# A change to a kernel

A Trainium2 kernel in raw Bass. Each change is traced through the code before it is run; then its result is given, and at the end why.

## The inputs

From the reference program:

~~~python
kernel_name = 'mk_decoder_preln_d1_seqx_r8_22faf7'
~~~

The reference program's inputs, by name, type and shape:

~~~text
x: float32 [32, 64, 256]
ctx_2048: float32 [32, 64, 256]
mask_BxSx4224_bf0: bool [32, 64, 528]
L0_attn_W_xy: float32 [512, 256]
L0_attn_ig_w: float32 [16, 16, 16]
L0_attn_ig_b: float32 [16, 16]
L0_attn_ag_w: float32 [16, 16, 16]
L0_attn_ag_b: float32 [16, 16]
L0_attn_a_param: float32 [256]
L0_attn_conv_w: float32 [4, 256]
L0_attn_conv_b: float32 [256]
L0_attn_W_resid: float32 [256, 256]
L0_xattn_wq: float32 [256, 256]
L0_xattn_wk: float32 [256, 256]
L0_xattn_wv: float32 [256, 256]
L0_xattn_wo: float32 [256, 256]
L0_ffn_Wg: float32 [8, 256, 256]
L0_ffn_Wu: float32 [8, 256, 256]
L0_ffn_Wd: float32 [8, 256, 256]
L0_ffn_Wr: float32 [256, 8]
L0_ffn_temperature: float32 [1]
~~~

## The kernel

This version passes the check below. Parts that the changes do not touch are left out, as marked.

~~~python
from contextlib import ExitStack
import concourse.bass as bass
from concourse import mybir
ALU = mybir.AluOpType
ACT = mybir.ActivationFunctionType
AX = mybir.AxisListType
F32 = mybir.dt.float32
F32R = mybir.dt.float32r
P = 128
SEQ = 64
D = 256
C = D // P
BLK = 512
TPB = BLK // P
SPB = BLK // SEQ
CW = 4
PADDED = SEQ + CW - 1
SCALE = 1.0 / 16.0
EPS = 1e-5
GOLDEN_CENTER = 0.36787944117144233
GOLDEN_LOWER = 0.21231792754821915
GOLDEN_UPPER = 0.5
ATANH_TERMS = 9
class Tally:
    def __init__(self, sem, per_block, base=0):
        self.sem, self.per_block, self.base = sem, per_block, base
    def start(self, eng):
        eng.sem_inc(self.sem, self.base)
    def at(self, b, k):
        return b * self.per_block + (k + self.base)
    def before(self, b):
        return self.at(b, 0)
def decoder_kernel(nc, x, ctx, ctx_t, w_xy_d, w_qko_d, w_stage1, w_stage2, channel_vecs, w_experts, temperature, out):
    tokens = x.shape[0]
    NB = tokens // BLK
    NT = tokens // P
    E = w_experts.shape[0]
    WE = w_experts.shape[2]
    STEPS = NB
    PAIR = 2 * STEPS
    EARLY = 2
    LOOPED = 4
# ... lines 43 to 45 left out
    with ExitStack() as stack:
        def sb(name, shape, dt=F32):
            return stack.enter_context(nc.sbuf_tensor(name, shape, dt))
        def sem(name):
            return stack.enter_context(nc.semaphore(name))
        def tally(name, per_block):
            return Tally(sem(name), per_block)
        def loop_tally(name, per_step):
            return Tally(sem(name), per_step, base=1)
# ... lines 55 to 89 left out
        h_lo = sb("h_lo", [P, 2, C, BLK], F32R)
        x1t_hi, x1t_lo, x2t_hi, x2t_lo = h_hi[:, 0], h_lo[:, 0], h_hi[:, 1], h_lo[:, 1]
        xr_pad = sb("xr_pad", [P, C, SPB, PADDED])
        gelu_y = sb("gelu_y", [P, C, BLK])
        xc = sb("xc", [P, C, BLK])
        sig = sb("sig", [P, 2, C, BLK])
        gated = sb("gated", [P, C, BLK])
        a = sb("a", [P, C, BLK])
        tnh = sb("tnh", [P, C, BLK])
        mult = sb("mult", [P, C, BLK])
        h = sb("h", [P, C, BLK])
        ctxt = sb("ctxt", [P, C, BLK])
        v_ctx = sb("v_ctx", [P, TPB, D])
        qt = sb("qt", [P, C, BLK])
        knt = sb("knt", [P, C, BLK])
        v_new = sb("v_new", [P, TPB, D])
        smax = sb("smax", [P, TPB])
        ssum = sb("ssum", [P, TPB])
        sinv = sb("sinv", [P, TPB])
        probs = sb("probs", [P, TPB, 2, 2, SEQ])
        probs_t = sb("probs_t", [P, TPB, 2, P])
        ot_hi = sb("ot_hi", [P, C, BLK], F32R)
        ot_lo = sb("ot_lo", [P, C, BLK], F32R)
        x3t = sb("x3t", [P, C, BLK])
        inside, dist, zone, golden, fallback, rank = (sb(n, [P, TPB, E]) for n in (
            "inside", "dist", "zone", "golden", "fallback", "rank"))
        gsum, none_in, fsum = (sb(n, [P, TPB]) for n in ("gsum", "none_in", "fsum"))
        above, equal = (probs_t[:, n, :, :].rearrange("p m q -> p (m q)").rearrange("p (t i j) -> p t i j", t=TPB, i=E)
                        for n in range(2))
        silu_g = sig
        h_raw = [gated, a]
        banks = [stack.enter_context(nc.psum_tensor(f"bank{n}", [P, BLK], F32)) for n in range(8)]
        pT = banks[0:2]
        pA = banks[2:4]
        pB = banks[4:6]
        pS = banks[6:8]
        s_x0 = sem("x_block0_in")
        s_xrest = sem("x_rest_in")
        s_w1 = sem("w1_in")
        s_w2 = sem("w2_in")
        s_vec = sem("vec_in")
        s_out = sem("out_written")
        s_ctxt = sem("ctx_t_in")
        s_ctx = sem("ctx_rows_in")
        s_ident = sem("ident_ready")
        s_const = sem("const_ready")
        s_sp_act = sem("softplus_act")
        s_setup = sem("dve_setup")
        s_wv_hi = sem("w_v_hi_ready")
        s_wv_lo = sem("w_v_lo_ready")
# ... lines 140 to 169 left out
        o_lo = tally("o_lo", C)
        q_done = tally("q_done", C)
        q_taken = tally("q_taken", C)
        k_done = tally("k_done", C)
        k_taken = tally("k_taken", C)
        v_done = tally("v_done", 2)
        v_taken = tally("v_taken", 2)
        score_done = tally("score_done", 2)
        max_done = tally("max_done", 4)
        sub_done = tally("sub_done", 4)
        exp_done = tally("exp_done", 2)
        sum_done = tally("sum_done", 2)
        pv_done = tally("pv_done", 2)
        x2_done = tally("x2_done", TPB)
        router_done = tally("router_done", 1)
        logits_done = tally("logits_done", 1)
        route_step = tally("route_step", 25)
        route_act = tally("route_act", 3)
        split3 = tally("x3_split", 2 * C)
# ... lines 189 to 198 left out
        R_DIST, R_RANKED = 2, 13
        SETUP_STEPS = 7 + ATANH_TERMS + 4
        def gu_banks(n, f):
            if isinstance(n, int) and n < EARLY:
                return banks[2], banks[3]
            return banks[2 * f], banks[2 * f + 1]
        def down_bank(half):
            return banks[4 + half]
        block = stack.enter_context(nc.Block())
        @block.sync
        def _(sp_eng):
# ... lines 210 to 215 left out
            sp_eng.dma_start(v_ctx[:], ctx_tiles[:, 0:TPB, :]).then_inc(s_ctx, 16)
            sp_eng.wait_ge(wlo_done.sem, wlo_done.before(EXPERT0))
            sp_eng.dma_start(w_raw[:], w_experts[0]).then_inc(s_landed, 16)
            for b in range(1, NB):
                sp_eng.wait_ge(score_done.sem, score_done.before(b))
                sp_eng.dma_start(ctxt[:], ctx_t[b]).then_inc(s_ctxt, 16)
                sp_eng.wait_ge(o_done.sem, o_done.before(b))
                sp_eng.dma_start(v_ctx[:], ctx_tiles[:, TPB * b:TPB * b + TPB, :]).then_inc(s_ctx, 16)
            with sp_eng.Fori(1, E) as e:
                sp_eng.wait_ge(wlo_done.sem, wlo_done.before(EXPERT0 + e))
                sp_eng.dma_start(w_raw[:], w_experts[bass.ds(e, 1)].rearrange("o p n -> (o p) n"))\
                    .then_inc(s_landed, 16)
# ... lines 228 to 233 left out
        def _(pool):
# ... lines 235 to 241 left out
            def split_landed(landing, n, hi, lo):
                pool.wait_ge(s_landed, landing * 16 + 16)
                pool.sem_inc(pool_passed, 1)
                pool.tensor_copy(hi, w_raw[:, 0:n]).then_inc(whi_done.sem, 1)
                pool.wait_ge(whi_done.sem, whi_done.at(landing, 1))
                pool.tensor_tensor(lo, w_raw[:, 0:n], hi.bitcast(F32), ALU.subtract).then_inc(wlo_done.sem, 1)
            def split_expert(e, parity):
                split_landed(EXPERT0 + e, WE, w_hi[:, parity, :], w_lo[:, parity, :])
            def inverse_deviation(n, b):
                pool.wait_ge(ln_stats[n].sem, ln_stats[n].at(b, TPB + 2))
                pool.tensor_tensor(rstd[:, n, :], var_eps[:, n, :], exponent[:], ALU.pow).then_inc(ln_rstd[n].sem, 1)
            def input_gate(b):
                for c in range(C):
                    pool.wait_ge(conv_step.sem, conv_step.at(b, CW * (c + 1)))
                    pool.wait_ge(gate_taken.sem, gate_taken.at(b, 2 * c + 1))
                    if b > 0:
                        pool.wait_ge(scan_step.sem, scan_step.before(b))
                    pool.tensor_tensor(gated[:, c, :], xc[:, c, :], sig[:, 0, c, :], ALU.mult)\
                        .then_inc(gated_done.sem, 1)
            def split_x3(b):
                cols = slice(BLK * b, BLK * b + BLK)
                for c in range(C):
                    pool.wait_ge(t_hi[2].sem, t_hi[2].at(b, c + 1))
                    pool.tensor_copy(x3t_hi[:, c, cols], x3t[:, c, :]).then_inc(split3.sem, 1)
                for c in range(C):
                    pool.wait_ge(split3.sem, split3.at(b, c + 1))
                    pool.tensor_tensor(x3t_lo[:, c, cols], x3t[:, c, :], x3t_hi[:, c, cols].bitcast(F32),
                                       ALU.subtract).then_inc(split3.sem, 1)
            def split_h(n, parity):
                for f in range(C):
                    pool.wait_ge(hraw_done.sem, hraw_done.at(n, f + 1))
                    pool.wait_ge(hhi_done.sem, hhi_done.at(n, f + 1))
                    pool.tensor_tensor(h_lo[:, parity, f, :], h_raw[parity][:, f, :],
                                       h_hi[:, parity, f, :].bitcast(F32), ALU.subtract).then_inc(hlo_done.sem, 1)
            def next_expert(e, parity):
                pool.wait_ge(down_done.sem, down_done.at((e - 1) * STEPS - 1, 2))
                split_expert(e, parity)
            pool.memset(xr_pad[:], 0.0).then_inc(s_const, 1)
            inverse_deviation(0, 0)
            pool.memset(earlier[:], 1.0).then_inc(s_const, 1)
            pool.wait_ge(s_const, 3)
            pool.affine_select(out=earlier[:], in_=earlier[:], compare_op=ALU.is_gt, fill=0.0, base=0,
                               pattern=[[1, E], [-1, E]], channel_multiplier=0).then_inc(s_const, 1)
            pool.memset(probs[:], 0.0).then_inc(s_const, 1)
            pool.wait_ge(s_w2, 16)
            pool.tensor_copy(w_v_hi[:], w_v[:]).then_inc(s_wv_hi, 1)
            pool.wait_ge(s_wv_hi, 1)
            pool.tensor_tensor(w_v_lo[:], w_v[:], w_v_hi[:].bitcast(F32), ALU.subtract).then_inc(s_wv_lo, 1)
            split_landed(QKO, WE, w_hi[:, 1, :], w_lo[:, 1, :])
            for i in range(NB + 1):
                if i == 0:
                    inverse_deviation(0, 1)
                if i < NB:
                    input_gate(i)
                if 0 < i < NB - 1:
                    inverse_deviation(0, i + 1)
                if i == 1:
                    split_expert(0, 0)
                if i >= 2:
                    split_x3(i - 2)
                if i < NB:
                    inverse_deviation(1, i)
                if i == NB:
                    pool.wait_ge(q_done.sem, q_done.at(NB - 1, C))
                    pool.wait_ge(k_done.sem, k_done.at(NB - 1, C))
                    pool.wait_ge(pv_done.sem, pv_done.at(NB - 1, 2))
                    split_expert(1, 1)
                    split_h(0, 0)
                if i >= 1:
                    inverse_deviation(2, i - 1)
            split_h(1, 1)
            split_x3(NB - 1)
            split_h(2, 0)
            split_h(3, 1)
            with pool.Fori(0, E // 2 - 1) as pair:
                for j in range(LOOPED, LOOPED + PAIR):
                    split_h(pair * PAIR + j, j % 2)
                    if j % STEPS == 0:
                        next_expert(pair * 2 + 1 + j // STEPS, (j // STEPS + 1) % 2)
            for n in range((E - 2) * STEPS + LOOPED, E * STEPS):
                split_h(n, n % 2)
        @block.scalar
        def _(act):
            for t in (silu_done, hhi_done):
                t.start(act)
            act.dma_start(vec[:], channel_vecs).then_inc(s_vec, 16)
            act.dma_start(temp[:], temperature.partition_broadcast(P)).then_inc(s_vec, 16)
            act.dma_start(w1[:], w_stage1).then_inc(s_w1, 16)
            act.dma_start(w2[:], w_stage2).then_inc(s_w2, 16)
            act.wait_ge(s_setup, 1)
            act.activation(sp[:, 1, :], sp[:, 0, :], ACT.Exp, scale=-1.0).then_inc(s_sp_act, 1)
            act.wait_ge(s_wxy_in, 16)
            act.activation(w_xy_hi[:].rearrange("p k n -> p (k n)"), w_raw[:, 0:C * 2 * D], ACT.Copy).then_inc(s_wxy_hi, 1)
            def copy_out(b, psum, dst, ready, k, taken):
                act.wait_ge(ready.sem, ready.at(b, k + 1))
                act.activation(dst, psum, ACT.Copy).then_inc(taken.sem, 1)
            def take_t(n, b, dst):
                for c in range(C):
                    copy_out(b, pT[c][:], dst[:, c, :], t_done[n], c, t_hi[n])
            def take_x3t(b):
                if b > 0:
                    act.wait_ge(split3.sem, split3.before(b))
                take_t(2, b, x3t)
            def take_xr(b):
                act.wait_ge(s_const, 2)
                if b > 0:
                    act.wait_ge(conv_step.sem, conv_step.before(b))
                for c in range(C):
                    copy_out(b, pA[c][:].rearrange("p (s t) -> p s t", s=SPB), xr_pad[:, c, :, CW - 1:PADDED],
                             xr_done, c, xr_taken)
            def gelus(b):
                if b > 0:
                    act.wait_ge(scan_step.sem, scan_step.before(b))
                for c in range(C):
                    act.wait_ge(y_done.sem, y_done.at(b, c + 1))
                    act.activation(gelu_y[:, c, :], pA[c][:], ACT.Gelu).then_inc(y_taken.sem, 1)
            def sigmoids(b, c):
                if b > 0:
                    act.wait_ge(gated_done.sem, gated_done.before(b))
                for g in range(2):
                    act.wait_ge(gate_done.sem, gate_done.at(b, 2 * c + g + 1))
                    act.activation(sig[:, g, c, :], pA[g][:], ACT.Sigmoid,
                                   bias=vec[:, c, 5 + g:6 + g]).then_inc(gate_taken.sem, 1)
            def decays(b):
                act.wait_ge(s_setup, SETUP_STEPS)
                if b > 0:
                    act.wait_ge(scan_step.sem, scan_step.before(b))
                act.wait_ge(gate_taken.sem, gate_taken.at(b, 4))
                for c in range(C):
                    act.activation(a[:, c, :], sig[:, 1, c, :], ACT.Exp,
                                   scale=neg_decay[:, c:c + 1]).then_inc(decay_done.sem, 1)
                for c in range(C):
                    act.wait_ge(decay_done.sem, decay_done.at(b, c + 1))
                    act.activation(mult[:, c, :], a[:, c, :], ACT.Square).then_inc(square_done.sem, 1)
            def tanhs(b):
                for c in range(C):
                    act.activation(tnh[:, c, :], sig[:, 1, c, :], ACT.Tanh,
                                   scale=decay[:, c:c + 1]).then_inc(decay_done.sem, 1)
            def roots(b):
                for c in range(C):
                    act.wait_ge(multsq_done.sem, multsq_done.at(b, c + 1))
                    act.activation(mult[:, c, :], tnh[:, c, :], ACT.Sqrt).then_inc(sqrt_done.sem, 1)
            def take_v(b, n):
                copy_out(b, pB[n][:].rearrange("p (t d) -> p t d", t=2), v_new[:, 2 * n:2 * n + 2, :], v_done, n, v_taken)
            def take_o(b):
                for c in range(C):
                    copy_out(b, pS[c][:], ot_hi[:, c, :], o_done, c, o_hi)
            def exponentials(b):
                for s in range(2):
                    act.wait_ge(sub_done.sem, sub_done.at(b, 4))
                    part = probs[SEQ * s:SEQ * s + SEQ, :, :, s, :]
                    act.activation(part, part, ACT.Exp, scale=SCALE).then_inc(exp_done.sem, 1)
            def take_tp(b):
                if b >= 2:
                    act.wait_ge(route_step.sem, route_step.before(b - 1))
                for n in range(2):
                    copy_out(b, pT[n][:].rearrange("p (t k q) -> p t k q", t=2, k=2),
                             probs_t[:, 2 * n:2 * n + 2, :, :], tp_done, n, tp_taken)
            def route_sigmoid(b):
                act.wait_ge(logits_done.sem, logits_done.at(b, 1))
                act.activation(inside[:], inside[:], ACT.Sigmoid).then_inc(route_act.sem, 1)
            def route_exponentials(b):
                act.wait_ge(route_step.sem, route_step.at(b, R_DIST))
                act.activation(golden[:], dist[:], ACT.Exp, scale=-10.0).then_inc(route_act.sem, 1)
                act.activation(fallback[:], dist[:], ACT.Exp, scale=-1.0 / 0.3).then_inc(route_act.sem, 1)
            def silu(n, f, parity):
                act.wait_ge(gu_done.sem, gu_done.at(n, f + 1))
                act.activation(silu_g[:, parity, f, :], gu_banks(n, f)[0][:], ACT.Silu).then_inc(silu_done.sem, 1)
            def round_h(n, parity):
                for f in range(C):
                    act.wait_ge(hraw_done.sem, hraw_done.at(n, f + 1))
                    act.activation(h_hi[:, parity, f, :], h_raw[parity][:, f, :], ACT.Copy).then_inc(hhi_done.sem, 1)
            take_t(0, 0, x1t_hi)
            take_xr(0)
            for i in range(NB + 1):
                if i < NB:
                    sigmoids(i, 0)
                if i >= 1:
                    take_t(1, i - 1, x2t_hi)
                if i < NB:
                    sigmoids(i, 1)
                if i < NB:
                    decays(i)
                    tanhs(i)
                else:
                    silu(0, 0, 0)
                if i == 0:
# ... lines 429 to 431 left out
                if i < NB:
                    roots(i)
                    gelus(i)
                if i >= 1:
                    for n in range(C):
                        copy_out(i - 1, pB[n][:], qt[:, n, :], q_done, n, q_taken)
                if 0 < i < NB - 1:
                    take_t(0, i + 1, x1t_hi)
                if i >= 1:
                    for n in range(C):
                        copy_out(i - 1, pS[n][:], knt[:, n, :], k_done, n, k_taken)
                if i == NB:
                    take_x3t(NB - 2)
                if i >= 1:
                    take_v(i - 1, 0)
                if 2 <= i < NB:
                    route_sigmoid(i - 2)
                if i < NB - 1:
                    take_xr(i + 1)
                if i >= 1:
                    exponentials(i - 1)
                if 2 <= i < NB:
                    route_exponentials(i - 2)
                if i == NB:
                    silu(0, 1, 0)
                if i >= 1:
                    take_tp(i - 1)
                    take_v(i - 1, 1)
                if i == NB:
                    round_h(0, 0)
                if i >= 1:
                    take_o(i - 1)
            silu(1, 0, 1)
            silu(1, 1, 1)
            route_sigmoid(NB - 2)
            round_h(1, 1)
            take_x3t(NB - 1)
            route_exponentials(NB - 2)
            silu(2, 0, 0)
            silu(2, 1, 0)
            round_h(2, 0)
            silu(3, 0, 1)
            silu(3, 1, 1)
            route_sigmoid(NB - 1)
            round_h(3, 1)
            route_exponentials(NB - 1)
            with act.Fori(0, E // 2 - 1) as pair:
                for j in range(LOOPED, LOOPED + PAIR):
                    for f in range(C):
                        silu(pair * PAIR + j, f, j % 2)
                    round_h(pair * PAIR + j, j % 2)
            for n in range((E - 2) * STEPS + LOOPED, E * STEPS):
                for f in range(C):
                    silu(n, f, n % 2)
                round_h(n, n % 2)
        @block.tensor
        def _(pe):
            for t in (gu_done, down_done):
                t.start(pe)
            def product(dst, lhs, rhs, done=None):
                for k in range(C):
                    last = pe.matmul(dst, lhs(k), rhs(k), start=(k == 0), stop=(k == C - 1))
                if done is not None:
                    last.then_inc(done.sem, 1)
            def split_product(dst, lhs_hi, lhs_lo, rhs_hi, rhs_lo, done=None):
                n = 0
                for k in range(C):
                    for p, q in ((lhs_hi, rhs_hi), (lhs_hi, rhs_lo), (lhs_lo, rhs_hi)):
                        last = pe.matmul(dst, p(k), q(k), start=(n == 0), stop=(n == 3 * C - 1))
                        n += 1
                if done is not None:
                    last.then_inc(done.sem, 1)
            def transposes(n, b):
                for c in range(C):
                    for t in range(TPB):
                        if c == 0:
                            pe.wait_ge(ln_done[n].sem, ln_done[n].at(b, t + 1))
                        last = pe.transpose(pT[c][:, P * t:P * t + P], xn[n][:, t, P * c:P * c + P], ident[:])
                    last.then_inc(t_done[n].sem, 1)
# ... lines 511 to 518 left out
            def y(b):
                for n in range(C):
                    pe.wait_ge(gate_taken.sem, gate_taken.at(b, C + n + 1))
                    cols = slice(D + P * n, D + P * n + P)
                    split_product(pA[n][:], lambda k: w_xy_hi[:, k, cols], lambda k: w_xy_lo[:, k, cols],
                                  lambda k: x1t_hi[:, k, :], lambda k: x1t_lo[:, k, :], y_done)
            def gates(b, c):
                pe.wait_ge(conv_step.sem, conv_step.at(b, CW * (c + 1)))
                for g in range(2):
                    if c > 0:
                        pe.wait_ge(gate_taken.sem, gate_taken.at(b, g + 1))
                    elif b > 0:
                        pe.wait_ge(x1_done.sem, x1_done.at(b - 1, g + 1))
                    else:
                        pe.wait_ge(xr_taken.sem, xr_taken.at(b, g + 1))
                    pe.matmul(pA[g][:], w_gates[:, g, c, :], xc[:, c, :], start=True, stop=True)\
                        .then_inc(gate_done.sem, 1)
            def resid(b):
                pe.wait_ge(scan_step.sem, scan_step.at(b, 4 * C))
                for t in range(TPB):
                    if b < NB - 1:
                        pe.wait_ge(xr_taken.sem, xr_taken.at(b + 1, t // 2 + 1))
                    else:
                        pe.wait_ge(y_taken.sem, y_taken.at(b, t // 2 + 1))
                    dst = pA[t // 2][:, D * (t % 2):D * (t % 2) + D]
                    product(dst, lambda k: h[:, k, P * t:P * t + P], lambda k: w_resid[:, k, :],
                            resid_done if t % 2 else None)
            def queries(b):
                pe.wait_ge(t_lo[1].sem, t_lo[1].at(b, C))
                if b > 0:
                    pe.wait_ge(v_taken.sem, v_taken.before(b))
                for n in range(C):
                    cols = slice(P * n, P * n + P)
                    split_product(pB[n][:], lambda k: w_q_hi[:, k, cols], lambda k: w_q_lo[:, k, cols],
                                  lambda k: x2t_hi[:, k, :], lambda k: x2t_lo[:, k, :], q_done)
            def keys(b):
                if b > 0:
                    pe.wait_ge(x2_done.sem, x2_done.before(b))
                    pe.wait_ge(logits_done.sem, logits_done.before(min(b, NB - 2)))
                for n in range(C):
                    cols = slice(P * n, P * n + P)
                    split_product(pS[n][:], lambda k: w_k_hi[:, k, cols], lambda k: w_k_lo[:, k, cols],
                                  lambda k: x2t_hi[:, k, :], lambda k: x2t_lo[:, k, :], k_done)
            def values(b, n):
                pe.wait_ge(q_taken.sem, q_taken.at(b, n + 1))
                for u in range(2):
                    tile = slice(P * (2 * n + u), P * (2 * n + u) + P)
                    split_product(pB[n][:, D * u:D * u + D], lambda k: x2t_hi[:, k, tile], lambda k: x2t_lo[:, k, tile],
                                  lambda k: w_v_hi[:, k, :], lambda k: w_v_lo[:, k, :], v_done if u else None)
            def scores(b):
                pe.wait_ge(s_ctxt, 16 * b + 16)
                pe.wait_ge(q_taken.sem, q_taken.at(b, C))
                pe.wait_ge(k_taken.sem, k_taken.at(b, C))
                for t in range(TPB):
                    pair = slice(P * t, P * t + P)
                    for m, key in enumerate((ctxt, knt)):
                        at = D * (t % 2) + P * m
                        for k in range(C):
                            last = pe.matmul(pS[t // 2][:, at:at + P], qt[:, k, pair], key[:, k, pair],
                                             start=(k == 0), stop=(k == C - 1))
                    if t % 2:
                        last.then_inc(score_done.sem, 1)
            def probs_transpose(b):
                pe.wait_ge(exp_done.sem, exp_done.at(b, 2))
                for t in range(TPB):
                    for m in range(2):
                        at = D * (t % 2) + P * m
                        last = pe.transpose(pT[t // 2][:, at:at + P],
                                            probs[:, t, m, :, :].rearrange("p s k -> p (s k)"), ident[:])
                    if t % 2:
                        last.then_inc(tp_done.sem, 1)
            def attend(b):
                pe.wait_ge(s_ctx, 16 * b + 16)
                pe.wait_ge(sub_done.sem, sub_done.at(b, 4))
                pe.wait_ge(v_taken.sem, v_taken.at(b, 2))
                if b == NB - 1:
                    pe.wait_ge(logits_done.sem, logits_done.at(NB - 2, 1))
                for c in range(C):
                    for t in range(TPB):
                        if c == 0:
                            pe.wait_ge(tp_taken.sem, tp_taken.at(b, t // 2 + 1))
                        for m, v in enumerate((v_ctx, v_new)):
                            last = pe.matmul(pS[c][:, P * t:P * t + P], v[:, t, P * c:P * c + P], probs_t[:, t, m, :],
                                             start=(m == 0), stop=(m == 1))
                    last.then_inc(o_done.sem, 1)
            def project(b):
                pe.wait_ge(o_lo.sem, o_lo.at(b, C))
                for t in range(TPB):
                    tile = slice(P * t, P * t + P)
                    split_product(pS[t // 2][:, D * (t % 2):D * (t % 2) + D], lambda k: ot_hi[:, k, tile],
                                  lambda k: ot_lo[:, k, tile], lambda k: w_o_hi[:, k, :], lambda k: w_o_lo[:, k, :],
                                  pv_done if t % 2 else None)
            def router(b):
                pe.wait_ge(t_hi[2].sem, t_hi[2].at(b, C))
                if b == NB - 2:
                    pe.wait_ge(sub_done.sem, sub_done.at(NB - 1, 4))
                else:
                    pe.wait_ge(x2_done.sem, x2_done.at(b, TPB))
                for t in range(TPB):
                    product(pS[0][:, E * t:E * t + E], lambda k: x3t[:, k, P * t:P * t + P], lambda k: w_r[:, k, :],
                            router_done if t == TPB - 1 else None)
            def gate_up(n, j, f):
                par, cols = (j // STEPS) % 2, slice(BLK * (j % STEPS), BLK * (j % STEPS) + BLK)
                for which in range(2):
                    def at(k):
                        start = (which * C + k) * D + P * f
                        return slice(start, start + P)
                    split_product(gu_banks(n, f)[which][:], lambda k: w_hi[:, par, at(k)], lambda k: w_lo[:, par, at(k)],
                                  lambda k: x3t_hi[:, k, cols], lambda k: x3t_lo[:, k, cols],
                                  gu_done if which else None)
            def gate_ups(n, j):
                for f in range(C):
                    pe.wait_ge(hraw_done.sem, hraw_done.at(n - 1, f + 1))
                    gate_up(n, j, f)
            def down(n, j):
                par = (j // STEPS) % 2
                pe.wait_ge(acc_done.sem, acc_done.before(n))
                pe.wait_ge(hlo_done.sem, hlo_done.at(n, C))
                for t in range(TPB):
                    def rows(f):
                        start = (2 * C + f) * D
                        return slice(start, start + D)
                    tile = slice(P * t, P * t + P)
                    split_product(down_bank(t // 2)[:, D * (t % 2):D * (t % 2) + D],
                                  lambda f: h_hi[:, j % 2, f, tile], lambda f: h_lo[:, j % 2, f, tile],
                                  lambda f: w_hi[:, par, rows(f)], lambda f: w_lo[:, par, rows(f)],
                                  down_done if t % 2 else None)
            pe.wait_ge(s_ident, 2)
            transposes(0, 0)
            pe.wait_ge(s_wxy_lo, 1)
            xr(0)
            pe.wait_ge(s_w1, 16)
            gates(0, 0)
            for i in range(NB + 1):
                if i >= 1:
                    transposes(1, i - 1)
                if i < NB:
                    gates(i, 1)
                if i < NB:
                    y(i)
                if 2 <= i < NB:
                    pe.wait_ge(t_lo[1].sem, t_lo[1].at(i - 1, C))
                    transposes(2, i - 2)
                if i == 1:
                    pe.wait_ge(wlo_done.sem, wlo_done.at(QKO, 1))
                    pe.wait_ge(s_wv_lo, 1)
                if i >= 1:
                    queries(i - 1)
                if 2 <= i < NB:
                    router(i - 2)
                if i < NB - 1:
                    transposes(0, i + 1)
                if i >= 1:
                    keys(i - 1)
                if i == NB:
                    transposes(2, NB - 2)
                if i >= 1:
                    values(i - 1, 0)
                    scores(i - 1)
                if i < NB - 1:
                    xr(i + 1)
                if i < NB:
                    resid(i)
                else:
                    pe.wait_ge(hraw_done.sem, hraw_done.at(0, 1))
                    gate_up(0, 0, 1)
                    router(NB - 2)
                if i >= 1:
                    probs_transpose(i - 1)
                    values(i - 1, 1)
                    attend(i - 1)
                if i < NB - 1:
                    gates(i + 1, 0)
                elif i == NB - 1:
                    pe.wait_ge(wlo_done.sem, wlo_done.at(EXPERT0, 1))
                    pe.wait_ge(x1_done.sem, x1_done.at(NB - 1, 2))
                    gate_up(0, 0, 0)
                else:
                    pe.wait_ge(hraw_done.sem, hraw_done.at(0, C))
                    gate_up(1, 1, 0)
                if i >= 1:
                    project(i - 1)
            down(0, 0)
            pe.wait_ge(hraw_done.sem, hraw_done.at(1, 1))
            gate_up(1, 1, 1)
            transposes(2, NB - 1)
            router(NB - 1)
            gate_ups(2, 2)
            down(1, 1)
            pe.wait_ge(split3.sem, split3.at(NB - 1, 2 * C))
            gate_ups(3, 3)
            down(2, 2)
            with pe.Fori(0, E // 2 - 1) as pair:
                for j in range(LOOPED, LOOPED + PAIR):
                    if j % STEPS == 0:
                        pe.wait_ge(wlo_done.sem, wlo_done.at(pair * 2 + (EXPERT0 + j // STEPS), 1))
                    gate_ups(pair * PAIR + j, j)
                    down(pair * PAIR + (j - 1), j - 1)
            for n in range((E - 2) * STEPS + LOOPED, E * STEPS + 1):
                if n < E * STEPS:
                    if n % STEPS == 0:
                        pe.wait_ge(wlo_done.sem, wlo_done.at(EXPERT0 + n // STEPS, 1))
# ... lines 721 to 723 left out
        def _(dve):
            for t in (hraw_done, acc_done):
                t.start(dve)
            def layernorm(n, b):
                if b > 0:
                    dve.wait_ge(t_done[n].sem, t_done[n].before(b))
                if n:
                    dve.wait_ge((x1_done, x2_done)[n - 1].sem, (x1_done, x2_done)[n - 1].at(b, (2, TPB)[n - 1]))
                for t in range(TPB):
                    dve.bn_stats(stats[:, n, t, :], x_all[:, TPB * b + t, :]).then_inc(ln_stats[n].sem, 1)
                for t in range(TPB):
                    dve.wait_ge(ln_stats[n].sem, ln_stats[n].at(b, t + 1))
                    ins = dve.bn_aggr(mv[:, n, t, :], stats[:, n, t, :])
                ins.then_inc(ln_stats[n].sem, 1)
                dve.wait_ge(ln_stats[n].sem, ln_stats[n].at(b, TPB + 1))
                dve.tensor_scalar(var_eps[:, n, :], mv[:, n, :, 1], EPS, None, ALU.add).then_inc(ln_stats[n].sem, 1)
            def normalize(n, b):
                dve.wait_ge(ln_rstd[n].sem, ln_rstd[n].at(b, 1))
                for t in range(TPB):
                    dve.tensor_scalar(xn[n][:, t, :], x_all[:, TPB * b + t, :], mv[:, n, t, 0:1], rstd[:, n, t:t + 1],
                                      ALU.subtract, ALU.mult).then_inc(ln_done[n].sem, 1)
            def rest_of_t(n, b, hi, lo):
                for c in range(C):
                    dve.wait_ge(t_hi[n].sem, t_hi[n].at(b, c + 1))
                    dve.tensor_tensor(lo[:, c, :], pT[c][:], hi[:, c, :].bitcast(F32), ALU.subtract)\
                        .then_inc(t_lo[n].sem, 1)
            def conv(b):
                if b > 0:
                    dve.wait_ge(gate_done.sem, gate_done.before(b))
                if b > 0:
                    dve.wait_ge(gated_done.sem, gated_done.before(b))
                for c in range(C):
                    dve.wait_ge(xr_taken.sem, xr_taken.at(b, c + 1))
                    view = xc[:, c, :].rearrange("p (s t) -> p s t", s=SPB)
                    for i in range(CW):
                        src = xr_pad[:, c, :, i:i + SEQ]
                        if i == 0:
                            ins = dve.tensor_scalar(view, src, vec[:, c, 0:1], vec[:, c, 4:5], ALU.mult, ALU.add)
                        else:
                            dve.wait_ge(conv_step.sem, conv_step.at(b, CW * c + i))
                            ins = dve.scalar_tensor_tensor(out=view, in0=src, scalar=vec[:, c, i:i + 1], in1=view,
                                                           op0=ALU.mult, op1=ALU.add)
                        ins.then_inc(conv_step.sem, 1)
            def multiplier_squared(b):
                for c in range(C):
                    dve.wait_ge(square_done.sem, square_done.at(b, c + 1))
                    dve.wait_ge(decay_done.sem, decay_done.at(b, C + c + 1))
                    dve.scalar_tensor_tensor(out=tnh[:, c, :], in0=mult[:, c, :], scalar=1.0, in1=tnh[:, c, :],
                                             op0=ALU.add, op1=ALU.mult).then_inc(multsq_done.sem, 1)
            def scan(b):
                if b > 0:
                    dve.wait_ge(resid_done.sem, resid_done.before(b))
                for c in range(C):
                    dve.wait_ge(square_done.sem, square_done.at(b, c + 1))
                    dve.memset(a[:, c, :].rearrange("p (s t) -> p s t", s=SPB)[:, :, 0:1], 0.0)\
                        .then_inc(scan_step.sem, 1)
                    dve.wait_ge(sqrt_done.sem, sqrt_done.at(b, c + 1))
                    dve.wait_ge(gated_done.sem, gated_done.at(b, c + 1))
                    dve.tensor_tensor(h[:, c, :], gated[:, c, :], mult[:, c, :], ALU.mult).then_inc(scan_step.sem, 1)
                    dve.wait_ge(scan_step.sem, scan_step.at(b, 4 * c + 2))
                    dve.tensor_tensor_scan(h[:, c, :], a[:, c, :], h[:, c, :], 0.0, ALU.mult, ALU.add)\
                        .then_inc(scan_step.sem, 1)
                    dve.wait_ge(scan_step.sem, scan_step.at(b, 4 * c + 3))
                    dve.wait_ge(y_taken.sem, y_taken.at(b, c + 1))
                    dve.tensor_tensor(h[:, c, :], h[:, c, :], gelu_y[:, c, :], ALU.mult).then_inc(scan_step.sem, 1)
            def x1(b):
                for n in range(2):
                    dve.wait_ge(resid_done.sem, resid_done.at(b, n + 1))
                    tiles = x_all[:, TPB * b + 2 * n:TPB * b + 2 * n + 2, :]
                    dve.tensor_tensor(tiles, pA[n][:].rearrange("p (t d) -> p t d", t=2), tiles, ALU.add)\
                        .then_inc(x1_done.sem, 1)
            def softmax_shift(b):
                def own(n, s):
                    return pS[n][SEQ * s:SEQ * s + SEQ, :].rearrange("p (t m s k) -> p t m s k", t=2, m=2, s=2)[:, :, :, s, :]
                for n in range(2):
                    dve.wait_ge(score_done.sem, score_done.at(b, n + 1))
                    for s in range(2):
                        dve.tensor_reduce(smax[SEQ * s:SEQ * s + SEQ, 2 * n:2 * n + 2], own(n, s), AX.XY, ALU.max)\
                            .then_inc(max_done.sem, 1)
                for n in range(2):
                    for s in range(2):
                        dve.wait_ge(max_done.sem, max_done.at(b, 2 * n + s + 1))
                        rows = slice(SEQ * s, SEQ * s + SEQ)
                        for u in range(2):
                            t = 2 * n + u
                            ins = dve.tensor_scalar(probs[rows, t, :, s, :], own(n, s)[:, u, :, :],
                                                    smax[rows, t:t + 1], None, ALU.subtract)
                        ins.then_inc(sub_done.sem, 1)
            def softmax_sum(b):
                dve.wait_ge(exp_done.sem, exp_done.at(b, 2))
                dve.tensor_reduce(ssum[:], probs[:].rearrange("p t m s k -> p t (m s k)"), AX.X, ALU.add)\
                    .then_inc(sum_done.sem, 1)
                dve.wait_ge(sum_done.sem, sum_done.at(b, 1))
                dve.reciprocal(sinv[:], ssum[:]).then_inc(sum_done.sem, 1)
            def rest_of_o(b):
                for c in range(C):
                    dve.wait_ge(o_hi.sem, o_hi.at(b, c + 1))
                    dve.tensor_tensor(ot_lo[:, c, :], pS[c][:], ot_hi[:, c, :].bitcast(F32), ALU.subtract)\
                        .then_inc(o_lo.sem, 1)
            def x2(b):
                dve.wait_ge(sum_done.sem, sum_done.at(b, 2))
                for t in range(TPB):
                    if t % 2 == 0:
                        dve.wait_ge(pv_done.sem, pv_done.at(b, t // 2 + 1))
                    tile = x_all[:, TPB * b + t, :]
                    dve.scalar_tensor_tensor(out=tile, in0=pS[t // 2][:, D * (t % 2):D * (t % 2) + D],
                                             scalar=sinv[:, t:t + 1], in1=tile, op0=ALU.mult, op1=ALU.add)\
                        .then_inc(x2_done.sem, 1)
            def route_logits(b):
                dve.wait_ge(router_done.sem, router_done.at(b, 1))
                dve.tensor_scalar(inside[:], pS[0][:, 0:TPB * E].rearrange("p (t e) -> p t e", t=TPB),
                                  inv_temp[:, 0:1], None, ALU.mult).then_inc(logits_done.sem, 1)
            def route_distance(b):
                dve.wait_ge(route_act.sem, route_act.at(b, 1))
                dve.tensor_scalar(zone[:], inside[:], GOLDEN_CENTER, None, ALU.subtract).then_inc(route_step.sem, 1)
                dve.wait_ge(route_step.sem, route_step.at(b, 1))
                dve.scalar_tensor_tensor(out=dist[:], in0=zone[:], scalar=-1.0, in1=zone[:], op0=ALU.mult,
                                         op1=ALU.max).then_inc(route_step.sem, 1)
                dve.wait_ge(route_step.sem, route_step.at(b, R_DIST))
                dve.tensor_scalar(zone[:], inside[:], GOLDEN_UPPER, None, ALU.is_le).then_inc(route_step.sem, 1)
                dve.wait_ge(route_step.sem, route_step.at(b, R_DIST + 1))
                dve.scalar_tensor_tensor(out=zone[:], in0=inside[:], scalar=GOLDEN_LOWER, in1=zone[:],
                                         op0=ALU.is_ge, op1=ALU.mult).then_inc(route_step.sem, 1)
            def spread(v):
                return v[:].unsqueeze(2).to_broadcast([P, TPB, E])
            def route_ranks(b):
                done = [R_DIST + 2]
                def step(ins):
                    done[0] += 1
                    ins.then_inc(route_step.sem, 1)
                    dve.wait_ge(route_step.sem, route_step.at(b, done[0]))
                fb_i = fallback[:].unsqueeze(3).to_broadcast([P, TPB, E, E])
                fb_j = fallback[:].unsqueeze(2).to_broadcast([P, TPB, E, E])
                dve.wait_ge(route_act.sem, route_act.at(b, 3))
                dve.wait_ge(route_step.sem, route_step.at(b, R_DIST + 2))
                step(dve.tensor_tensor(golden[:], golden[:], zone[:], ALU.mult))
                step(dve.tensor_reduce(gsum[:], golden[:], AX.X, ALU.add))
                step(dve.tensor_scalar(none_in[:], gsum[:], 1e-8, None, ALU.is_lt))
                step(dve.tensor_tensor(above, fb_j, fb_i, ALU.is_gt))
                step(dve.tensor_tensor(equal, fb_j, fb_i, ALU.is_equal))
                dve.wait_ge(s_const, 5)
                step(dve.tensor_tensor(equal, equal, earlier[:].unsqueeze(1).to_broadcast([P, TPB, E, E]), ALU.mult))
                step(dve.tensor_tensor(above, above, equal, ALU.add))
                step(dve.tensor_reduce(rank[:], above, AX.X, ALU.add))
                step(dve.scalar_tensor_tensor(out=fallback[:], in0=rank[:], scalar=2.0, in1=fallback[:],
                                              op0=ALU.is_lt, op1=ALU.mult))
                assert done[0] == R_RANKED
            def route_weights(b):
                done = [R_RANKED]
                def step(ins):
                    done[0] += 1
                    ins.then_inc(route_step.sem, 1)
                    dve.wait_ge(route_step.sem, route_step.at(b, done[0]))
                step(dve.tensor_reduce(fsum[:], fallback[:], AX.X, ALU.add))
                step(dve.tensor_scalar(fsum[:], fsum[:], 1e-8, None, ALU.max))
                step(dve.reciprocal(fsum[:], fsum[:]))
                step(dve.tensor_tensor(fsum[:], fsum[:], none_in[:], ALU.mult))
                step(dve.tensor_tensor(fallback[:], fallback[:], spread(fsum), ALU.mult))
                step(dve.tensor_scalar(none_in[:], none_in[:], -1.0, 1.0, ALU.mult, ALU.add))
                step(dve.tensor_tensor(golden[:], golden[:], spread(none_in), ALU.mult))
                step(dve.tensor_tensor(golden[:], golden[:], fallback[:], ALU.add))
                step(dve.tensor_reduce(gsum[:], golden[:], AX.X, ALU.add))
                step(dve.tensor_scalar(gsum[:], gsum[:], 1e-8, None, ALU.max))
                step(dve.reciprocal(gsum[:], gsum[:]))
                step(dve.tensor_tensor(combine[:, TPB * b:TPB * b + TPB, :], golden[:], spread(gsum), ALU.mult))
                assert done[0] == route_step.per_block
            def gated_up(n, f, parity):
                dve.wait_ge(silu_done.sem, silu_done.at(n, f + 1))
                dve.wait_ge(gu_done.sem, gu_done.at(n, f + 1))
                dve.tensor_tensor(h_raw[parity][:, f, :], gu_banks(n, f)[1][:], silu_g[:, parity, f, :], ALU.mult)\
                    .then_inc(hraw_done.sem, 1)
            def gated_ups(n, parity):
                dve.wait_ge(hlo_done.sem, hlo_done.before(n - 1))
                for f in range(C):
                    gated_up(n, f, parity)
            def accumulate(n, e, blk):
                dve.wait_ge(acc_done.sem, acc_done.before(n))
                for t in range(TPB):
                    if t % 2 == 0:
                        dve.wait_ge(down_done.sem, down_done.at(n, t // 2 + 1))
                    at = TPB * blk + t
                    weight = combine[:, at, e:e + 1] if isinstance(e, int) else combine[:, at, bass.ds(e, 1)]
                    dve.scalar_tensor_tensor(out=x_all[:, at, :], in0=down_bank(t // 2)[:, D * (t % 2):D * (t % 2) + D],
                                             scalar=weight, in1=x_all[:, at, :], op0=ALU.mult, op1=ALU.add)\
                        .then_inc(acc_done.sem, 1)
# ... lines 909 to 911 left out
            def setup(ins):
                steps[0] += 1
                ins.then_inc(s_setup, 1)
                dve.wait_ge(s_setup, steps[0])
# ... lines 916 to 920 left out
            dve.tensor_tensor(w_xy_lo[:].rearrange("p k n -> p (k n)"), w_raw[:, 0:C * 2 * D],
                              w_xy_hi[:].rearrange("p k n -> p (k n)").bitcast(F32), ALU.subtract).then_inc(s_wxy_lo, 1)
            rest_of_t(0, 0, x1t_hi, x1t_lo)
            setup(dve.reciprocal(inv_temp[:], temp[:]))
            dve.wait_ge(s_sp_act, 1)
# ... lines 926 to 941 left out
            for i in range(NB + 1):
                if i < NB - 1:
                    if i == 0:
                        dve.wait_ge(s_xrest, 16)
                    layernorm(0, i + 1)
                if i == 0:
                    normalize(0, i + 1)
                    rest_of_t(0, i + 1, x1t_hi, x1t_lo)
                if i < NB:
                    multiplier_squared(i)
                if 0 < i < NB - 1:
                    normalize(0, i + 1)
                if i == NB:
                    gated_up(0, 0, 0)
                if 2 <= i < NB:
                    route_logits(i - 2)
                if i == NB:
                    route_ranks(NB - 3)
                    route_weights(NB - 3)
                if i < NB:
                    scan(i)
                if 0 < i < NB - 1:
                    rest_of_t(0, i + 1, x1t_hi, x1t_lo)
                if 3 <= i < NB:
                    route_ranks(i - 3)
                    route_weights(i - 3)
                if i >= 1:
                    softmax_shift(i - 1)
                if i == NB:
                    route_logits(NB - 2)
                if 2 <= i < NB:
                    route_distance(i - 2)
                if i < NB - 1:
                    conv(i + 1)
                if i < NB:
                    x1(i)
                    layernorm(1, i)
                else:
                    gated_up(0, 1, 0)
                if i >= 1:
                    softmax_sum(i - 1)
                if i < NB:
                    normalize(1, i)
                if i >= 1:
                    rest_of_o(i - 1)
                if i == NB:
                    gated_up(1, 0, 1)
                if i >= 1:
                    x2(i - 1)
                    layernorm(2, i - 1)
                if i < NB:
                    rest_of_t(1, i, x2t_hi, x2t_lo)
                if i >= 1:
                    normalize(2, i - 1)
            accumulate(0, 0, 0)
            gated_up(1, 1, 1)
            route_distance(NB - 2)
            route_ranks(NB - 2)
            gated_ups(2, 0)
            accumulate(1, 0, 1)
            route_weights(NB - 2)
            route_logits(NB - 1)
            gated_ups(3, 1)
            accumulate(2, 0, 2)
            route_distance(NB - 1)
            route_ranks(NB - 1)
            route_weights(NB - 1)
            with dve.Fori(0, E // 2 - 1) as pair:
                for j in range(LOOPED, LOOPED + PAIR):
                    gated_ups(pair * PAIR + j, j % 2)
                    accumulate(pair * PAIR + (j - 1), pair * 2 + (j - 1) // STEPS, (j - 1) % STEPS)
            for n in range((E - 2) * STEPS + LOOPED, E * STEPS + 1):
                if n < E * STEPS:
                    gated_ups(n, n % 2)
                accumulate(n - 1, (n - 1) // STEPS, (n - 1) % STEPS)
def lay_rows(w):
    return w.reshape(2, 128, -1).transpose(1, 0, 2)
def kernel(**inputs):
# ... lines 1020 to 1025 left out
    def block_diagonal(w):
        out = np.zeros((2, 8, 16, 8, 16), w.dtype)
        for n in range(8):
            out[:, n, :, n, :] = w.reshape(2, 8, 16, 16)[:, n]
        return out.reshape(2, 128, 128).transpose(1, 0, 2)
    def flat(*parts):
        return np.ascontiguousarray(np.concatenate([p.reshape(128, -1) for p in parts], axis=1))
    def channels(a):
        return a.reshape(2, 128).T.reshape(128, 2, 1)
# ... lines 1035 to 1057 left out
    args = [nc.dram_tensor(n, a.shape, mybir.dt.from_np(a.dtype), kind="ExternalInput").ap() for n, a in arrays.items()]
    out = nc.dram_tensor("out", (tokens, d), F32, kind="ExternalOutput").ap()
# ... lines 1060 to 1063 left out
~~~

## The check

Each version is built for the chip and then run in the instruction-level simulator with its race detector on. The run must end, and the outputs must be finite and agree with the reference within bounds. A version can fail by a data race, a semaphore race, a deadlock, NaN or inf, wrong values, a read of memory that it has not written, or a refusal by the build. The simulator fills memory that was never written with NaN and refuses most reads of bytes that still belong to an earlier tile. The race detector takes semaphore waits and drains, with what follows from them, as order. Queue order serves between TensorE's matmuls and transposes, except in the row-tile case below; on another engine it does not order a compute instruction's write after an earlier compute instruction's read, whatever the distance. It also counts as data races, when nothing orders them, two engines on one PSUM bank and 32-partition quadrant, reads included; two matmuls from different row tiles of one tiling mode into one bank and quadrant; and two Pool instructions in which different Q7 cores both read or both write the same 16 partitions, the cores being counted from each operand's start partition. A wait on an engine's compute instruction covers its earlier compute instructions. Most reads of SBUF or PSUM bytes last written under another tensor's name are refused, padding included.

## Change 1, to the kernel above

~~~diff
--- before.py
+++ after.py
@@ -114,8 +114,7 @@
         inside, dist, zone, golden, fallback, rank = (sb(n, [P, TPB, E]) for n in (
             "inside", "dist", "zone", "golden", "fallback", "rank"))
         gsum, none_in, fsum = (sb(n, [P, TPB]) for n in ("gsum", "none_in", "fsum"))
-        above, equal = (probs_t[:, n, :, :].rearrange("p m q -> p (m q)").rearrange("p (t i j) -> p t i j", t=TPB, i=E)
-                        for n in range(2))
+        above, equal = (v[:, 0, 0:TPB * E * E].rearrange("p (t i j) -> p t i j", t=TPB, i=E) for v in (tnh, mult))
         silu_g = sig
         h_raw = [gated, a]
         banks = [stack.enter_context(nc.psum_tensor(f"bank{n}", [P, BLK], F32)) for n in range(8)]
@@ -301,14 +300,14 @@
                     split_x3(i - 2)
                 if i < NB:
                     inverse_deviation(1, i)
-                if i == NB:
-                    pool.wait_ge(q_done.sem, q_done.at(NB - 1, C))
-                    pool.wait_ge(k_done.sem, k_done.at(NB - 1, C))
-                    pool.wait_ge(pv_done.sem, pv_done.at(NB - 1, 2))
-                    split_expert(1, 1)
+                else:
                     split_h(0, 0)
                 if i >= 1:
                     inverse_deviation(2, i - 1)
+            pool.wait_ge(q_done.sem, q_done.at(NB - 1, C))
+            pool.wait_ge(k_done.sem, k_done.at(NB - 1, C))
+            pool.wait_ge(pv_done.sem, pv_done.at(NB - 1, 2))
+            split_expert(1, 1)
             split_h(1, 1)
             split_x3(NB - 1)
             split_h(2, 0)
@@ -392,8 +391,6 @@
                     part = probs[SEQ * s:SEQ * s + SEQ, :, :, s, :]
                     act.activation(part, part, ACT.Exp, scale=SCALE).then_inc(exp_done.sem, 1)
             def take_tp(b):
-                if b >= 2:
-                    act.wait_ge(route_step.sem, route_step.before(b - 1))
                 for n in range(2):
                     copy_out(b, pT[n][:].rearrange("p (t k q) -> p t k q", t=2, k=2),
                              probs_t[:, 2 * n:2 * n + 2, :, :], tp_done, n, tp_taken)
@@ -450,7 +447,7 @@
                     take_xr(i + 1)
                 if i >= 1:
                     exponentials(i - 1)
-                if 2 <= i < NB:
+                if 2 <= i < NB - 1:
                     route_exponentials(i - 2)
                 if i == NB:
                     silu(0, 1, 0)
@@ -461,6 +458,8 @@
                     round_h(0, 0)
                 if i >= 1:
                     take_o(i - 1)
+                if i == NB - 1:
+                    route_exponentials(i - 2)
             silu(1, 0, 1)
             silu(1, 1, 1)
             route_sigmoid(NB - 2)
@@ -590,13 +589,13 @@
             def attend(b):
                 pe.wait_ge(s_ctx, 16 * b + 16)
                 pe.wait_ge(sub_done.sem, sub_done.at(b, 4))
-                pe.wait_ge(v_taken.sem, v_taken.at(b, 2))
                 if b == NB - 1:
                     pe.wait_ge(logits_done.sem, logits_done.at(NB - 2, 1))
                 for c in range(C):
                     for t in range(TPB):
                         if c == 0:
                             pe.wait_ge(tp_taken.sem, tp_taken.at(b, t // 2 + 1))
+                            pe.wait_ge(v_taken.sem, v_taken.at(b, t // 2 + 1))
                         for m, v in enumerate((v_ctx, v_new)):
                             last = pe.matmul(pS[c][:, P * t:P * t + P], v[:, t, P * c:P * c + P], probs_t[:, t, m, :],
                                              start=(m == 0), stop=(m == 1))
@@ -650,8 +649,6 @@
             pe.wait_ge(s_w1, 16)
             gates(0, 0)
             for i in range(NB + 1):
-                if i >= 1:
-                    transposes(1, i - 1)
                 if i < NB:
                     gates(i, 1)
                 if i < NB:
@@ -696,6 +693,8 @@
                 else:
                     pe.wait_ge(hraw_done.sem, hraw_done.at(0, C))
                     gate_up(1, 1, 0)
+                if i < NB:
+                    transposes(1, i)
                 if i >= 1:
                     project(i - 1)
             down(0, 0)
@@ -962,14 +961,11 @@
                     scan(i)
                 if 0 < i < NB - 1:
                     rest_of_t(0, i + 1, x1t_hi, x1t_lo)
-                if 3 <= i < NB:
-                    route_ranks(i - 3)
-                    route_weights(i - 3)
                 if i >= 1:
                     softmax_shift(i - 1)
                 if i == NB:
                     route_logits(NB - 2)
-                if 2 <= i < NB:
+                if 2 <= i < NB - 1:
                     route_distance(i - 2)
                 if i < NB - 1:
                     conv(i + 1)
@@ -982,16 +978,20 @@
                     softmax_sum(i - 1)
                 if i < NB:
                     normalize(1, i)
+                if i == NB - 1:
+                    route_ranks(i - 3)
                 if i >= 1:
                     rest_of_o(i - 1)
+                if i == NB - 1:
+                    route_weights(i - 3)
+                    route_distance(i - 2)
                 if i == NB:
                     gated_up(1, 0, 1)
+                if i < NB:
+                    rest_of_t(1, i, x2t_hi, x2t_lo)
                 if i >= 1:
                     x2(i - 1)
                     layernorm(2, i - 1)
-                if i < NB:
-                    rest_of_t(1, i, x2t_hi, x2t_lo)
-                if i >= 1:
                     normalize(2, i - 1)
             accumulate(0, 0, 0)
             gated_up(1, 1, 1)
~~~

### Trace

1. Hunks, in order.
 - `above`, `equal` move from `probs_t` to `tnh[:, 0, 0:TPB*E*E]` and `mult[:, 0, ...]`.
 - Pool: `split_h(0, 0)` and `inverse_deviation(2, NB-1)` go before the three waits and `split_expert(1, 1)`.
 - ACT: `take_tp` loses its `route_step` wait.
 - ACT: `route_exponentials(NB-3)` goes after `take_o(NB-2)`.
 - PE: `attend` takes `v_taken` per half instead of whole.
 - PE: `transposes(1, i)` (banks 0, 1) runs at the end of trip i, before `project(i-1)`.
 - DVE: `route_ranks(0)`, `route_weights(0)` and `route_distance(1)` move later in trip 3.
 - DVE: `rest_of_t(1, i)` precedes `x2(i-1)`.

2. Sizes. The unrolled indices 0 to 3 with `LOOPED = 4` and `j % STEPS` fit NB = 4. The old view held 2*128 = 256 elements for 4*E*E, so E = 8. The new slice is 256 of 512 fp32 columns, a plain split into (4, 8, 8). All users are DVE operations on SBUF starting at partition 0. No space grows. The declarations in lines 55 to 89 are left out; `tnh` and `mult` are separate printed `sb` tensors.

3. Can `above` in `tnh` meet the recurrent block? The first `route_ranks` is at i = 3, after `scan(3)`. ACT reads `tnh` last in `roots(3)`, and `scan(3)` waits `sqrt_done.at(3, c+1)`. The DVE writes of `tnh` precede that Sqrt through `multsq_done`. No later `tanhs` exists, since it is under `i < NB`. Closed.

4. Can `equal` in `mult` meet a read? `scan` reads `mult` in the product with `gated`, incrementing `scan_step`; the DVE then waits `scan_step.at(b, 4*c+2)`. The write-after-read on DVE has a semaphore. ACT's writes of `mult` (Square, Sqrt) precede `sqrt_done`. The read of `above` follows writes of the same name by `step`, each waited on. Later ranks(1), (2), (3) follow waited steps as well.

5. `take_tp` without its wait: who else touches `probs_t`? Only `attend` on PE reads it. `take_tp(b)` waits `tp_done` from transposes issued after `attend(b-1)`, and a wait covers earlier PE instructions. Routing no longer uses the buffer.

6. Routing counts in trip 3. `route_act`: sigmoid(0) gives 1, exponentials(0) 3 (i = 2, still allowed by `i < NB - 1`), sigmoid(1) 4, exponentials(1) 6. `route_step`: distance(0) ends at 4, ranks(0) at 13, weights(0) at 25, distance(1) at 29. `route_exponentials(1)` waits 25+2 = 27, so weights(0) has finished with `golden` and `fallback` before ACT writes them. `zone` and `dist` are rewritten by distance(1) after ranks(0), which waited `route_act` 3 and thus ACT's reads of `dist`. `inside` for block 1 is set by sigmoid(1), waited at 4. `route_logits(2)` rewrites it in trip 4 behind `router(2)`, which waits `sub_done.at(3, 4)`, DVE work later than distance(1).

7. Does the late exponentials(1) make a cycle? ACT reaches it after `take_o(2)`. DVE order is normalize(1,3), ranks(0), rest_of_o(2), weights(0), distance(1), rest_of_t(1,3). rest_of_o(2) needs `take_o(2)`, already issued by ACT. rest_of_t(1,3) needs ACT's `take_t(1,3)` at the start of trip 4, after exponentials(1), whose input distance(1) is earlier on DVE. The chain goes forward only.

8. `transposes(1, i)` into banks 0 and 1: are they free? For i ≥ 1 the last content is `probs_transpose(i-1)`; `attend(i-1)` waits `tp_taken` 1 and 2 before. For i = 0 it is `transposes(0, 1)`, read by ACT and then by `rest_of_t(0, 1)`; `normalize(1, 0)` comes later on DVE and `ln_done[1]` covers it. Between, `gate_up(0, 0, 0)` uses banks 2 and 3.

9. Who overwrites it next? In trip 1, `queries(0)` waits `t_lo[1].at(0, C)` before `transposes(0, 2)`. In trips 2 and 3 the printed wait on `t_lo[1].at(i-1, C)` precedes `transposes(2, i-2)`. In trip 4 `queries(3)` waits before `transposes(2, 2)`. `x2t_hi` is overwritten only after `t_done[1](i)`, which follows `values(i-1, 1)` and `keys(i-1)` on PE.

10. Can the earlier `rest_of_t(1, i)` deadlock with `x2(i-1)`? It waits for `take_t(1, i)`, behind `sigmoids(i+1, 0)`. Those need `gates(i+1, 0)`, which PE issues before `transposes(1, i)`, and Pool's `input_gate(i)`. The gates need conv(i+1) and x1(i), both earlier on DVE. `transposes(1, i)` needs normalize(1, i), also earlier. None needs `x2(i-1)` or `project(i-1)`. Then `project(i-1)` needs rest_of_o(i-1), earlier too. Pool's `inverse_deviation(2, i-1)` stalls until layernorm(2, i-1), but its `input_gate(i)` and `inverse_deviation(1, i)` come before. No cycle for i = 0, 2 or 3. The definition of `xn` is left out; normalize(2, i-1) still follows rest_of_t(1, i), as before.

11. `attend` halves. t = 0, 1 read `v_new[:, 0:2]` and `probs_t[:, 0:2]`, covered by `v_taken` 1 and `tp_taken` 1; t = 2, 3 wait for count 2 of each. ACT meanwhile reads pT[1] and pB[1] while PE writes pS[0], so no bank is shared. The scores in pS are released by `sub_done.at(b, 4)`. c = 1 follows all waits.

12. Pool tail. Question: does `split_h(0, 0)` before `pv_done` overwrite live data? It writes `h_lo[:, 0]`, i.e. `x1t_lo`, last read by `y(3)`. `hraw_done(0, 1)` follows `gu_done` of `gate_up(0, 0, 0)`, after `y(3)` on PE. `x2t_lo` is parity 1, written by `split_h(1, 1)`, still behind the three waits. `w_hi[:, 1]` is also written behind them.

13. Other uses of that order. `down(0, 0)` may start earlier: banks 4 and 5 were read by `take_v(3, 0)` and `take_v(3, 1)`, before `round_h(0, 0)`, whose count `split_h` waits on. `gate_ups(2, 2)` needs block 2 of `x3t_lo`; `split_x3(2)` precedes `split_h(0, 0)`, and `down(0, 0)` waits `hlo_done`. `gate_up(1, 1, 0)` needs block 1; `split_x3(1)` precedes `inverse_deviation(1, 3)`, which reaches PE by `ln_done[1](3)`.

14. Pool progress. `split_h(0, 0)` waits `gated_up(0, 1, 0)` and `round_h(0, 0)`, neither of which needs expert 1. `inverse_deviation(2, 3)` waits x2(3), which needs `project(3)`, fed by rest_of_o(3) and gated_up(1, 0, 1) through expert-0 weights. Expert 1 is first needed in the loop, behind `wlo_done`; its DMA waits only for expert 0's split.

15. Forecast: no fault is found. The riskiest new access is `above`/`equal` over `tnh` and `mult` in trip 3, closed by `dve.wait_ge(sqrt_done.sem, sqrt_done.at(b, c + 1))` and the `scan_step` waits. The left-out lines remain the residual doubt. The version should pass.

Verdict before the run: it passes the check (chance of passing: 90 in 100).

### Result

The version passed the check.

## Why change 1 passed

A near version deadlocked:

~~~text
DeadlockException: Deadlock detected!
simulate(): machine quiescent with 28 timeline(s) still parked — deadlock:
  core 0 I-1652: parked on SemWait { wait: SyncWait { sync_type: semaphore, id: 137, ant_name: Some("probs_t_taken"), wait_mode: sem_ge_imm, wait_value: Some(5), wait_reg: None }, receive_overhead_ns: 12 }
  core 0 I-192: parked on SemWait { wait: SyncWait { sync_type: semaphore, id: 120, ant_name: Some("ln2_stats"), wait_mode: sem_ge_imm, wait_value: Some(24), wait_reg: None }, receive_overhead_ns: 35 }
[cut]
~~~

From that version to this one:

~~~diff
--- before.py
+++ after.py
@@ -448,5 +448,5 @@
                 if i >= 1:
                     exponentials(i - 1)
-                if 2 <= i < NB:
+                if 2 <= i < NB - 1:
                     route_exponentials(i - 2)
                 if i == NB:
@@ -459,4 +459,6 @@
                 if i >= 1:
                     take_o(i - 1)
+                if i == NB - 1:
+                    route_exponentials(i - 2)
             silu(1, 0, 1)
             silu(1, 1, 1)
@@ -964,5 +966,5 @@
                 if i == NB:
                     route_logits(NB - 2)
-                if 2 <= i < NB:
+                if 2 <= i < NB - 1:
                     route_distance(i - 2)
                 if i < NB - 1:
@@ -977,10 +979,11 @@
                 if i < NB:
                     normalize(1, i)
-                if 3 <= i < NB:
+                if i == NB - 1:
                     route_ranks(i - 3)
                 if i >= 1:
                     rest_of_o(i - 1)
-                if 3 <= i < NB:
+                if i == NB - 1:
                     route_weights(i - 3)
+                    route_distance(i - 2)
                 if i == NB:
                     gated_up(1, 0, 1)
~~~

The easiest break was the routing order in trip `i = NB - 1`. The code fixes it through one counter: `route_step` has 25 counts per block, so `at(1, 1)` is 26 and `at(1, R_DIST)` is 27, whereas `route_distance(0)` leaves it at 4.

The near version kept `route_distance(1)` ahead of `route_ranks(0)` and `route_weights(0)`. Its first increment gives 5, then DVE waits for 26, with the missing increments behind it on its own queue. Those `route_distance` lines now follow `route_weights(i - 3)`.

The printed waits fit as downstream victims. `probs_t_taken` at 5 is likely `attend(2)`: ACT sits in `route_exponentials(1)`, waiting for 27, ahead of `take_tp(2)`. `ln2_stats` at 24 is likely Pool's `inverse_deviation(1, 3)`, because DVE never reaches `layernorm(1, 3)`. The DVE and ACT waits are not in the visible message.

The DVE move alone would still close a cycle (not run): `route_weights(0)` follows `rest_of_o(2)`, which needs `take_o(2)`, behind ACT's wait for 27. Placing `route_exponentials(i - 2)` after `take_o(i - 1)` prevents that. The simulator pass settles nothing about the chip.

The trace in hindsight. The forecast was right. Steps 6 and 7 decided it: counts 4, 13, 25, 29, the wait for 27, and `take_o(2)` ahead of the late exponentials. Step 15 names the `tnh`/`mult` views as riskiest; the near run points to the routing order that steps 6 and 7 check instead.

Step 14 is false where it says `project(3)` is "fed by rest_of_o(3) and gated_up(1, 0, 1)": `project` waits only on `o_lo`, and `gated_up(1, 0, 1)` merely precedes `x2(3)` on DVE. It is also too narrow where it says that expert 1's DMA "waits only for expert 0's split": on the sync queue that DMA stands behind the block loop, whose last waits are `score_done.before(3)` and `o_done.before(3)`. Neither needs expert 1, so its conclusion stands.

Steps 2 and 10 noted left-out declarations of buffers, among them `xn`; the pass settles that doubt for the simulator.

To carry over. When steps sharing one cumulative semaphore are moved on an engine's queue, recompute every absolute wait in the new order, then check that the other engine's wait on it does not stand ahead of work the increments need.
